# A change to a kernel

A Trainium2 kernel in Tile. Each change is traced through the code before it is run; then its result is given, and at the end why.

## The inputs

From the reference program:

~~~python
kernel_name = 'mk_sandwich_d1_jaxref_r4_8b3aa0'
~~~

The reference program's inputs, by name, type and shape:

~~~text
L0_attn_x: float32 [4, 1024, 256]
L0_attn_Wq: float32 [256, 256]
L0_attn_bq: float32 [256]
L0_attn_Wk: float32 [256, 256]
L0_attn_bk: float32 [256]
L0_attn_Wv: float32 [256, 256]
L0_attn_bv: float32 [256]
L0_attn_Wp: float32 [256, 256]
L0_attn_bp: float32 [256]
L0_ffn_w1_w: float32 [1024, 256]
L0_ffn_w1_s: float32 [1024]
L0_ffn_w2_w: float32 [1024, 256]
L0_ffn_w2_s: float32 [1024]
L0_ffn_h1_w: float32 [1024, 1024]
L0_ffn_h1_s: float32 [1024]
L0_ffn_h2_w: float32 [1024, 1024]
L0_ffn_h2_s: float32 [1024]
L0_ffn_w3_w: float32 [256, 1024]
L0_ffn_w3_s: float32 [256]
~~~

## The kernel

This version passes the check below. Parts that the changes do not touch are left out, as marked.

~~~python
from contextlib import ExitStack
import concourse.bass as bass
import concourse.tile as tile
from concourse import mybir
from concourse._compat import with_exitstack
from concourse.masks import make_identity
F32 = mybir.dt.float32
F32R = mybir.dt.float32r
I32 = mybir.dt.int32
AF = mybir.ActivationFunctionType
# ... lines 11 to 16 stand in the diff
@with_exitstack
def sandwich_kernel(
    ctx: ExitStack,
    tc: tile.TileContext,
    x: bass.AP,
    wqT: bass.AP,
    bq: bass.AP,
    wkT: bass.AP,
    bk: bass.AP,
    wvT: bass.AP,
    bv: bass.AP,
    wpT: bass.AP,
    bp: bass.AP,
    w1T: bass.AP,
    s1: bass.AP,
    w2T: bass.AP,
    s2: bass.AP,
    h1T: bass.AP,
    sh1: bass.AP,
    h2T: bass.AP,
    sh2: bass.AP,
    w3T: bass.AP,
    s3: bass.AP,
    out: bass.AP,
):
    nc = tc.nc
    B, T, C = x.shape
    F = w1T.shape[1]
    KC = C // P
    NF = F // P
    DH = C // HEADS
    NG = HEADS // 4
    NT = T // P
    NQ = T // 512
    SCALE = DH ** -0.5
    assert DH == 16 and T == 1024 and C == 256
    const = ctx.enter_context(tc.tile_pool(name="const", bufs=1))
    small = ctx.enter_context(tc.tile_pool(name="small", bufs=4))
    x_sb = const.tile([P, B, NT, C], F32, tag="x", name="x_sb")
    def load_x(b, sl):
        nc.sync.dma_start(x_sb[:, b, sl, :], x[b].rearrange("(n p) c -> p n c", p=P)[:, sl, :])
    for i in range(2):
        load_x(0, bass.ts(i, NT // 2))
    ident = const.tile([P, P], F32, tag="ident", name="ident")
    make_identity(nc, ident)
    s1_sb = const.tile([P, NF], F32, tag="s1", name="s1_sb")
    s2_sb = const.tile([P, NF], F32, tag="s2", name="s2_sb")
    sh1_sb = const.tile([P, NF], F32, tag="sh1", name="sh1_sb")
    sh2_sb = const.tile([P, NF], F32, tag="sh2", name="sh2_sb")
    s3_bc = const.tile([P, C], F32, tag="s3", name="s3_bc")
    w1_sb = const.tile([P, KC, F], F32R, tag="w1", name="w1_sb")
    w2_sb = const.tile([P, KC, F], F32R, tag="w2", name="w2_sb")
    h1a_sb = const.tile([P, NF // 2, F], F32R, tag="h1a", name="h1a_sb")
    fxnT_sb = [
        const.tile([P, KC, 512], F32R, tag=f"fxnT{i}", name=f"fxnT{i}_sb") for i in range(2)
    ]
    flag_sb = const.tile([1, 1], I32, tag="flag", name="flag_sb")
    wp_sb = const.tile([P, KC, C], F32, tag="wp", name="wp_sb")
    bz_bc = const.tile([P, C], F32, tag="bz", name="bz_bc")
    yT_last = const.tile([P, KC, 512], F32, tag="yTl", name="yT_last")
    row_ones_t = const.tile([1, P], F32, tag="row_ones_t", name="row_ones_t")
    nc.vector.memset(row_ones_t, 1.0)
    mhalf = const.tile([P, NT], F32, tag="mhalf", name="mhalf")
    nc.gpsimd.memset(mhalf, -0.5)
    def rstd(var, n, tag):
        ve = small.tile([P, n], F32, tag=f"ve{n}", name=f"ve_{tag}")
        nc.gpsimd.tensor_scalar(ve, var, EPS, None, ALU.add)
        rs = small.tile([P, n], F32, tag=f"rsp{n}", name=f"rsp_{tag}")
        nc.gpsimd.tensor_tensor(rs, ve, mhalf[:, :n], ALU.pow)
        return rs
    def stats(zs, tag):
        n = len(zs)
        mv = small.tile([P, n, 2], F32, tag=f"mvp{n}", name=f"mvp_{tag}")
        for i, z in enumerate(zs):
            st = small.tile([P, 6], F32, tag="bnst", name=f"bnstp_{tag}_{i}")
            nc.vector.bn_stats(st, z)
            nc.vector.bn_aggr(mv[:, i, :], st)
        return mv, rstd(mv[:, :, 1], n, tag)
# ... lines 95 to 103 stand in the diff
        bq_sb = ac.tile([P, KC], F32, tag="bq", name="bq_sb")
        bk_sb = ac.tile([P, KC], F32, tag="bk", name="bk_sb")
        avg = ac.tile([P, P], F32, tag="avg", name="avg")
        nc.vector.memset(avg, 1.0 / C)
        row_ones = ac.tile([P, 1], F32, tag="row_ones", name="row_ones")
        nc.vector.memset(row_ones, 1.0)
        ones_r = ac.tile([P, P], F32R, tag="ones_r", name="ones_r")
        nc.vector.tensor_scalar(ones_r, ident, 0.0, 1.0, ALU.mult, ALU.add)
        negmax = ac.tile([P, 4, 4, 32], F32, tag="negmax", name="negmax")
        nc.gpsimd.memset(negmax, 0.0)
        a2 = actx.enter_context(tc.tile_pool(name="a2", bufs=2))
        a3 = actx.enter_context(tc.tile_pool(name="a3", bufs=5))
        raw_w = {}
        for name, w in (("q", wqT), ("k", wkT), ("v", wvT), ("p", wpT)):
            raw_w[name] = a3.tile([P, 2, KC, C], F32, tag="e", name=f"raw_{name}")
            nc.scalar.dma_start(raw_w[name][:, 0], w.rearrange("(k p) o -> p k o", p=P))
        bv_cols = a3.tile([P, KC + 1, P], F32, tag="e", name="bv_cols", padded_shape=[P, 8, P])
        for dst, src in ((bq_sb, bq), (bk_sb, bk), (bv_cols[:, KC, 0:KC], bv)):
            nc.scalar.dma_start(dst, src)
        nc.scalar.dma_start(bz_bc, bp.partition_broadcast(P))
        warm = ac.tile([P, 1], F32, tag="warm", name="warm")
        nc.scalar.activation(warm, row_ones, AF.Exp)
        alpha_of = {}
# ... lines 127 to 141 stand in the diff
            nc.vector.tensor_add(sgn, w, sgn)
            for i in range(KC):
                nc.vector.tensor_mul(dst[:, i, :], sgn[:, i, :], alpha[:, :C])
        def projection_bias():
# ... lines 146 to 158 stand in the diff
            nc.sync.dma_start(s3_bc, s3.partition_broadcast(P))
        LEAD = 2
        STEPS = NT
        BLOCKS = B * NG * NQ
        total = BLOCKS * STEPS
# ... lines 164 to 173 stand in the diff
            def measure(half):
                tiles = range(half * NT // 2, (half + 1) * NT // 2)
                mv_of[half] = stats([x_sb[:, b, n, :] for n in tiles], f"x{b}_{half}")
            def norm(half, engine):
                mv, rs = mv_of.pop(half)
                xn = a2.tile([P, NT // 2, C], F32, tag="xn", name=f"xn_{b}_{half}")
                for i in range(NT // 2):
                    engine.tensor_scalar(
                        xn[:, i, :], x_sb[:, b, half * NT // 2 + i, :], mv[:, i, 0:1],
                        rs[:, i : i + 1], ALU.subtract, ALU.mult,
                    )
                xn_of[half] = xn
# ... lines 186 to 214 stand in the diff
                measure(h)
                norm(h, nc.gpsimd)
            return (
                [lambda h=h: ahead(h) for h in range(2)],
                [lambda h=h, k=k: turn(h, k) for h in range(2) for k in range(KC)],
                [lambda m=m: value(m) for m in range(NT // 2)],
            )
        def group_jobs(grp):
            b, c = divmod(grp, KC)
            def part(is_q, j, engine=nc.gpsimd):
                w, tag = (wq_sb, "q") if is_q else (wk_sb, "k")
                if j == 0:
                    pieces_of[grp, is_q] = [
# ... lines 228 to 244 stand in the diff
            if grp == 0:
                return part
            return [lambda i=i, j=j: part(i, j) for i in (True, False) for j in range(NQ)]
        def spread(u, queues=(nc.sync,)):
            grp, i = divmod(u, 2)
            q_of[u] = [
                a2.tile([P, T], F32R, tag=f"qs{n}", name=f"qs{n}_{u}") for n in range(2)
            ]
            k_of[u] = a2.tile([P, T], F32R, tag="ks", name=f"ks_{u}")
            for g in (2, 3, 0, 1):
                rows = slice(64 * i + 16 * g, 64 * i + 16 * g + 16)
                for half in range(2):
                    to = slice(32 * g + 16 * half, 32 * g + 16 * half + 16)
                    for dst, src in (
                        (q_of[u][0], pieces_of[grp, True][0]),
                        (q_of[u][1], pieces_of[grp, True][1]),
                        (k_of[u], pieces_of[grp, False][half]),
                    ):
                        queue = queues[half % len(queues)]
                        queue.dma_start(dst[to, :].bitcast(F32), src[rows, :].bitcast(F32))
# ... lines 265 to 282 stand in the diff
                z = z_of[b, half]
                mv, rs = stats([z[:, i, :] for i in range(NT // 2)], f"z{b}_{half}")
                for i in range(NT // 2):
                    n = half * NT // 2 + i
                    nc.gpsimd.tensor_scalar(
                        z[:, i, :], z[:, i, :], mv[:, i, 0:1], rs[:, i : i + 1],
                        ALU.subtract, ALU.mult,
                    )
                    nc.gpsimd.tensor_add(x_sb[:, b, n, :], x_sb[:, b, n, :], z[:, i, :])
            return [lambda m=m: project(m) for m in range(2)] + [finish]
        def middle_input():
            st = {}
            def norm():
                tiles = [x_sb[:, 0, i, :] for i in range(4)]
                mv, rs = stats(tiles, "m0")
                st["xn"] = a2.tile([P, NT // 2, C], F32, tag="xn", name="xn_m0")
                for i, t in enumerate(tiles):
                    nc.gpsimd.tensor_scalar(
                        st["xn"][:, i, :], t, mv[:, i, 0:1], rs[:, i : i + 1],
# ... lines 302 to 335 stand in the diff
            nc.vector.tensor_tensor(full, nm[:, :, 0, :], nm[:, :, 1, :], ALU.min)
            high = small.tile([P, 4, 4], F32R, tag="nmhigh", name=f"nmhigh_{blk}")
            nc.vector.tensor_copy(high, full)
# ... lines 339 to 353 stand in the diff
            rows = slice(32 * g, 32 * g + 32)
            if n < 2:
# ... lines 356 to 367 stand in the diff
                    y_of[blk][32 * g : 32 * g + 32, cols],
                    v_of[b][:, n, :, :].rearrange("p h d -> p (h d)")[
                        :, bass.ds((4 * g4 + g) * (DH + 1), 32)
                    ],
                    e_of[s][g // 2][:, g % 2, cols],
# ... lines 373 to 378 stand in the diff
            if g4 == 0:
                yT_of[b, qb] = (
# ... lines 381 to 388 stand in the diff
                yn[:, :, 0:DH], yt[:, :, 0:DH],
                r.unsqueeze(2).to_broadcast([P, 16, DH]), ALU.mult,
            )
            yq = yt.rearrange("p c f -> p (c f)")
            nc.vector.transpose(yq, yn.rearrange("p c f -> p (c f)"))
            for g in range(4):
# ... lines 395 to 402 stand in the diff
            at = b * NG * NQ * STEPS + first
# ... lines 404 to 423 stand in the diff
            place((total - 16 + k, 1), lambda k=k, turn=turn: turn(k))
        for b in range(1, B):
            place((40 * b - 39, 0), lambda b=b: load_x(b, slice(0, NT)))
        raw_of = {}
        bits = ac.tile([P, 512], I32, tag="bits", name="bits")
        nc.gpsimd.memset(bits, 0)
        def weight_jobs():
            loads, stay, pass_by = [], [], []
            for dst, src in ((w1_sb, w1T), (w2_sb, w2T), (h1a_sb, h1T[0 : F // 2, :])):
                sv = src.rearrange("(k p) o -> p k o", p=P)
                for k in range(0, sv.shape[1], 2):
                    loads.append(
                        lambda to=dst[:, k : k + 2, :], frm=sv[:, k : k + 2, :]:
                        nc.gpsimd.dma_start(to, frm)
                    )
                for k in range(sv.shape[1]):
                    stay += [dst[:, k, bass.ts(j, 512)] for j in range(F // 512)]
            for src in (h1T[F // 2 : F, :], h2T, w3T):
                sv = src.rearrange("(k p) o -> p k o", p=P)
                width = min(512, sv.shape[2])
                n = 512 // width
                for k in range(0, sv.shape[1], n):
                    pass_by += [
                        sv[:, k : k + n, bass.ts(j, width)] for j in range(sv.shape[2] // width)
                    ]
            def gather(w):
                nc.vector.tensor_tensor(bits, bits, w.bitcast(I32), ALU.bitwise_or)
            def load(i):
                if i < len(pass_by):
                    raw_of[i] = a2.tile([P, 512], F32, tag="wraw", name=f"wraw_{i}", bufs=1)
                    nc.sync.dma_start(
                        raw_of[i].rearrange("p (k o) -> p k o", o=pass_by[i].shape[2]), pass_by[i]
                    )
            def take(i):
                gather(raw_of.pop(i))
                load(i + 1)
            def decide():
                nc.vector.tensor_scalar(bits, bits, 0xFFF, None, ALU.bitwise_and)
# ... lines 462 to 470 stand in the diff
                + [lambda i=i: take(i) for i in range(len(pass_by))]
                + [decide]
            )
# ... lines 474 to 481 stand in the diff
        measure, norm, turn, value = batch_jobs(0)
        part = group_jobs(0)
        magnitudes("q")
        magnitudes("k")
        nc.vector.tensor_scalar(bq_sb, bq_sb, SCALE, None, ALU.mult)
        measure(0)
        measure(1)
        norm(0, nc.vector)
        binarize("q", wq_sb)
        for k in range(KC):
            turn(0, k)
        part(True, 0)
        norm(1, nc.vector)
        for k in range(KC):
            turn(1, k)
        binarize("k", wk_sb)
        part(True, 1, nc.vector)
        part(False, 0, nc.vector)
        part(False, 1, nc.vector)
        magnitudes("v")
        spread(0, (nc.sync, nc.scalar))
        binarize("v", wv_sb)
        place((first, 0), lambda: magnitudes("p"))
        place((first + 1, 0), lambda: binarize("p", wp_sb))
        place((first + 2, 0), projection_bias)
        for m in range(NT // 2):
            place((first + 3 + m, 0), lambda m=m: value(m))
        place((4, 0), load_scales)
        for s in range(first, total + 2):
            a = s - first
            second = 0 <= s < total
# ... lines 513 to 542 stand in the diff
        nc.scalar.activation(warm, row_ones, AF.Silu)
    def mlp(tag, low_too):
        with ExitStack() as fctx:
            def pool(name, bufs, **space):
                return fctx.enter_context(
                    tc.tile_pool(name=name + tag, bufs=bufs, reuse_waits="tile", **space)
                )
            fw = pool("fw", 1)
            f2 = pool("f2", 2)
            fctx.enter_context(tc.manual_schedule())
            ps_f = pool("ps_f", 5, space=PSUM)
            ps_o = pool("ps_o", 3, space=PSUM)
            blocks = B * T // 512
            per_batch = T // 512
            h1b_sb = fw.tile([P, NF // 2, F], F32R, tag="h1b", name="h1b_sb" + tag)
            h2_sb = fw.tile([P, NF, F], F32R, tag="h2", name="h2_sb" + tag)
            w3_sb = fw.tile([P, NF, C], F32R, tag="w3", name="w3_sb" + tag)
            w1_w, w2_w, h1_w, h2_w, w3_w = (
                (w1_sb,), (w2_sb,), (h1a_sb, h1b_sb), (h2_sb,), (w3_sb,)
            )
            def rows(w, k):
                n = w[0].shape[1]
                return w[k // n][:, k % n, :]
            def half_k(name, dtype=F32):
                return f2.tile([P, 512], dtype, tag="t", name=name, bufs=4)
            def pair_c(name):
                return f2.tile([P, 2, C], F32, tag="z", name=name)
            def fetch(raw, wT, ks, cols):
                raw = raw.rearrange("p (k o) -> p k o", o=cols.stop - cols.start)
                n = ks.stop - ks.start
                nc.sync.dma_start(
                    raw[:, :n, :], wT.rearrange("(k p) o -> p k o", p=P)[:, ks, cols]
                )
                return raw[:, :n, :]
            for dst, wT, parts in (
                (h1b_sb, h1T[F // 2 : F, :], 2), (h2_sb, h2T, 4), (w3_sb, w3T, 1)
            ):
                n = dst.shape[1] // parts
                for i in range(parts):
                    ks = bass.ts(i, n)
                    nc.gpsimd.dma_start(
                        dst[:, ks, :], wT.rearrange("(k p) o -> p k o", p=P)[:, ks, :]
                    )
            if low_too:
                for w in (w1_w, w2_w, h1_w, h2_w, w3_w):
                    for t in w:
                        for k in range(t.shape[1]):
                            nc.vector.tensor_copy(t[:, k, :], t[:, k, :].bitcast(F32))
            def low_piece(w, wT, ks, cols, name):
                raw = fetch(half_k("raw_" + name), wT, ks, cols)
                lo = half_k("low_" + name, F32R).rearrange(
                    "p (k o) -> p k o", o=cols.stop - cols.start
                )[:, : ks.stop - ks.start, :]
                for k in range(ks.start, ks.stop):
                    i = k - ks.start
                    nc.vector.tensor_sub(
                        lo[:, i, :], raw[:, i, :], rows(w, k)[:, cols].bitcast(F32)
                    )
                return lo
            def split(hi, lo, full):
                nc.vector.tensor_copy(hi, full)
                nc.vector.tensor_sub(lo, full, hi.bitcast(F32))
            def pieces(name):
                return [
                    f2.tile([P, NF, 512], F32R, tag=f"h{i}", name=f"{name}_{i}") for i in range(2)
                ]
            def tokens(blk, i):
                b, j = divmod(blk, per_batch)
                return x_sb[:, b, 4 * j + i, :]
            def products(w, wT, src, cs, name, done):
                n_k = len(w) * w[0].shape[1]
                out = {}
                def run(c, ks):
                    if c not in out:
                        out[c] = ps_f.tile([P, 512], F32, tag="f", name=f"{name}_{c}")
                    cols = slice(P * c, P * c + P)
                    lo = None
                    for k in ks:
                        if low_too and k % 4 == 0:
                            lo = low_piece(
                                w, wT, slice(k, min(k + 4, n_k)), cols, f"{name}_{c}_{k}"
                            )
                        ws = [rows(w, k)[:, cols]] + ([lo[:, k % 4, :]] if low_too else [])
                        for i, wk in enumerate(ws):
# ... lines 627 to 635 left out
                for c in cs:
                    run(c, range(n_k - 2, n_k) if c in head else range(n_k))
                    done(c, out.pop(c))
            xn_of, xnT_of_blk = {}, {}
            warm2 = f2.tile([P, 1], F32, tag="warm", name="warm" + tag, bufs=1)
            def norm(blk):
                mv, rs = stats([tokens(blk, i) for i in range(4)], f"f{tag}{blk}")
                xn_of[blk] = [pair_c(f"fxn{tag}_{blk}_{i}") for i in range(2)]
                for i in range(4):
                    nc.gpsimd.tensor_scalar(
                        xn_of[blk][i // 2][:, i % 2, :], tokens(blk, i), mv[:, i, 0:1],
                        rs[:, i : i + 1], ALU.subtract, ALU.mult,
                    )
            def turn(blk):
                xnT = fxnT_sb
                for k in range(KC):
                    tr = ps_o.tile([P, 512], F32, tag="o", name=f"ftr{tag}_{blk}_{k}")
                    for i in range(4):
                        nc.tensor.transpose(
                            tr[:, bass.ts(i, P)],
                            xn_of[blk][i // 2][:, i % 2, bass.ts(k, P)], ident,
                        )
                    split(xnT[0][:, k, :], xnT[1][:, k, :], tr)
                xnT_of_blk[blk] = xnT
            def hidden(blk, name, w, wT, scale, src, beside):
                dst = pieces(f"{name}{tag}_{blk}")
                def done(c, ps):
                    g = half_k(f"{name}f{tag}_{blk}_{c}")
                    nc.scalar.activation(g, ps, AF.Gelu, scale=scale[:, c : c + 1])
                    split(dst[0][:, c, :], dst[1][:, c, :], g)
                    for job in beside.get(c, ()):
                        job()
                products(w, wT, src, list(range(NF)), f"{name}{tag}_{blk}", done)
                return dst
            def gated(blk):
                xnT = xnT_of_blk.pop(blk)
                h = pieces(f"h{tag}_{blk}")
                gates = {}
                def gate(c, ps):
                    gates[c] = half_k(f"gate{tag}_{blk}_{c}")
                    nc.scalar.activation(gates[c], ps, AF.Silu, scale=s1_sb[:, c : c + 1])
                products_of = []
                def pieces_behind():
                    c, g = products_of.pop(0)
                    split_act(h[0][:, c, :], h[1][:, c, :], g)
                def split_act(hi, lo, full):
                    nc.scalar.copy(hi, full)
                    rests.append((hi, lo, full))
                rests = []
                def up(c, ps):
                    g = half_k(f"hf{tag}_{blk}_{c}")
                    nc.vector.scalar_tensor_tensor(
                        g, ps, s2_sb[:, c : c + 1], gates.pop(c), ALU.mult, ALU.mult
                    )
                    products_of.append((c, g))
                    rest()
                def rest():
                    for hi, lo, full in rests:
                        nc.vector.tensor_sub(lo, full, hi.bitcast(F32))
                    rests.clear()
                for c in range(NF):
                    products(w1_w, w1T, xnT, [c], f"p1{tag}_{blk}", gate)
                    if products_of:
                        pieces_behind()
                    products(w2_w, w2T, xnT, [c], f"p2{tag}_{blk}", up)
                pieces_behind()
                rest()
                nc.scalar.activation(warm2, s3_bc[:, 0:1], AF.Gelu)
                return h
            def down(blk, g2):
                zs = [pair_c(f"fz{tag}_{blk}_{i}") for i in range(2)]
                z = [zs[i // 2][:, i % 2, :] for i in range(4)]
                out_ps = {}
                def run(i, ks):
                    if i not in out_ps:
                        out_ps[i] = ps_o.tile([P, 512], F32, tag="o", name=f"fzp{tag}_{blk}_{i}")
                    lo = None
                    for k in ks:
                        if low_too and k % 2 == 0:
                            lo = low_piece(
                                w3_w, w3T, slice(k, k + 2), slice(0, C), f"w3{tag}_{blk}_{i}_{k}"
                            )
                        ws = [w3_sb[:, k, :]] + ([lo[:, k % 2, :]] if low_too else [])
                        for n, wk in enumerate(ws):
                            for j in range(2):
                                nc.tensor.matmul(
                                    out_ps[i][:, :C], g2[j][:, k, bass.ts(i, P)], wk,
# ... lines 723 to 730 left out
                for i in range(4):
                    run(i, range(NF - 2, NF) if i in head else range(NF))
                    nc.vector.tensor_mul(z[i], out_ps[i][:, :C], s3_bc)
                    if at_end and i == 2:
                        first = stats(z[:3], f"fz{tag}{blk}")
                def measure():
                    return stats(z, f"fz{tag}{blk}")
                def finish(mv, rs):
# ... lines 739 to 743 left out
                    nc.sync.dma_start(
                        out[b, bass.ts(j, 512), :].rearrange("(n p) c -> p n c", p=P),
                        x_sb[:, b, bass.ts(j, 4), :],
# ... lines 747 to 750 left out
                for i in range(4):
                    mv, rs = first if i < 3 else last
# ... lines 753 to 756 left out
                    engine = nc.gpsimd if i < 3 else nc.vector
                    engine.tensor_add(tokens(blk, i), tokens(blk, i), z[i])
# ... lines 759 to 762 left out
            def last_projection():
                zps = []
                for m in range(2):
                    zp = ps_o.tile([P, 512], F32, tag="o", name=f"zp{tag}_{m}")
                    for i in range(2):
                        to = zp[:, bass.ts(i, C)]
                        nc.tensor.matmul(to, row_ones_t, bz_bc[0:1, :], start=True, stop=False)
                        for k in range(KC):
                            nc.tensor.matmul(
                                to, yT_last[:, k, bass.ts(2 * m + i, P)], wp_sb[:, k, :],
                                start=False, stop=(k == KC - 1),
                            )
                        zps.append(to)
                mv, rs = stats(zps, f"z{tag}")
                zs = [pair_c(f"z{tag}_{i}") for i in range(2)]
                for i, zp in enumerate(zps):
                    z = zs[i // 2][:, i % 2, :]
                    nc.vector.tensor_scalar(
                        z, zp, mv[:, i, 0:1], rs[:, i : i + 1], ALU.subtract, ALU.mult
                    )
                    to = x_sb[:, B - 1, NT // 2 + i, :]
                    nc.gpsimd.tensor_add(to, to, z)
            xnT_of_blk[0] = fxnT_sb
# ... lines 786 to 801 left out
    few = nc.values_load(flag_sb)
# ... lines 803 to 806 left out
def kernel(**inputs):
# ... lines 808 to 816 left out
    ins = [
# ... lines 818 to 830 left out
    for i, v in enumerate(ins):
        name = f"in_{i}_dram"
        arrays[name] = np.ascontiguousarray(v)
        args.append(
            nc.dram_tensor(name, v.shape, mybir.dt.from_np(v.dtype), kind="ExternalInput").ap()
        )
    args.append(
# ... lines 838 to 843 left out
~~~

## The check

Each version is built for the chip and then run in the instruction-level simulator with its race detector on. The run must end, and the outputs must be finite and agree with the reference within bounds. A version can fail by a data race, a semaphore race, a deadlock, NaN or inf, wrong values, a read of memory that it has not written, or a refusal by the build. The simulator fills memory that was never written with NaN and refuses most reads of bytes that still belong to an earlier tile. Tile gives a tile its slot at its first write; tiles of one tag take their slots in the order in which the code first writes them, while other ready work may be reordered; a deadlock over slots is found when the kernel is built.

## Change 1, to the kernel above

~~~diff
--- before.py
+++ after.py
@@ -11,6 +11,7 @@
 ALU = mybir.AluOpType
 AX = mybir.AxisListType
 PSUM = bass.MemoryType.PSUM
+SYNC = mybir.DependencyInfo(mybir.DependencyClass.Sync, mybir.DependencyReason.DATA)
 P = 128
 HEADS = 16
 EPS = 1e-5
@@ -95,9 +96,34 @@
     with ExitStack() as actx:
         ac = actx.enter_context(tc.tile_pool(name="ac", bufs=1))
         actx.enter_context(tc.manual_schedule())
-        ps_a = actx.enter_context(tc.tile_pool(name="ps_a", bufs=2, space=PSUM))
-        ps_b = actx.enter_context(tc.tile_pool(name="ps_b", bufs=3, space=PSUM))
-        ps_y = actx.enter_context(tc.tile_pool(name="ps_y", bufs=1, space=PSUM))
+        ps = actx.enter_context(tc.tile_pool(name="ps", bufs=1, space=PSUM))
+        through = ps.tile([P, 7, 512], F32, tag="through", name="through")
+        taken = [0]
+        written, read = ({i: [] for i in range(7)} for _ in range(2))
+        def bank():
+            taken[0] += 1
+            return taken[0] % 7
+        def state(access, engine, after, others, operands=()):
+            for other in others:
+                tc.declare_no_dep(
+                    access.ins, group=other, keep=[*after, *operands], reason="another bank"
+                )
+            for earlier in after:
+                tc.add_manual_dep(access.ins, earlier.name, SYNC, reason="the same bank")
+            tc.add_to_no_dep_group(engine, access.ins)
+            return access.ins
+        def put(b, access, operands=()):
+            state(access, "PE", read[b], ("ACT", "DVE"), operands)
+            if read[b]:
+                written[b].clear()
+                read[b] = []
+            written[b].append(access.ins)
+        def got(banks, engine, access, for_pe=False):
+            others = [o for o in ("PE", "ACT", "DVE") if o != engine and not (for_pe and o == "PE")]
+            after = [i for b in banks for i in written[b]]
+            for b in banks:
+                read[b].append(access.ins)
+            return state(access, engine, after, others)
         wq_sb = ac.tile([P, KC, C], F32, tag="wq", name="wq_sb")
         wk_sb = ac.tile([P, KC, C], F32, tag="wk", name="wk_sb")
         wv_sb = ac.tile([P, KC, C], F32, tag="wv", name="wv_sb")
@@ -127,15 +153,16 @@
         def magnitudes(name):
             w, mag = raw_w[name][:, 0], raw_w[name][:, 1]
             nc.scalar.activation(mag, w, AF.Abs)
-            alpha_of[name] = ps_b.tile([P, 512], F32, tag="b", name=f"alpha_ps_{name}")
+            t = alpha_of[name] = bank()
             for i in range(KC):
-                nc.tensor.matmul(
-                    alpha_of[name][:, :C], avg, mag[:, i, :], start=(i == 0), stop=(i == KC - 1)
-                )
+                put(t, nc.tensor.matmul(
+                    through[:, t, :C], avg, mag[:, i, :], start=(i == 0), stop=(i == KC - 1)
+                ))
         def binarize(name, dst):
             w, sgn = raw_w[name][:, 0], raw_w[name][:, 1]
             alpha = a2.tile([P, 512], F32, tag="full", name=f"alpha_{name}")
-            nc.vector.tensor_copy(alpha[:, :C], alpha_of.pop(name)[:, :C])
+            t = alpha_of.pop(name)
+            got([t], "DVE", nc.vector.tensor_copy(alpha[:, :C], through[:, t, :C]))
             nc.vector.tensor_scalar(sgn, w, 0.0, None, ALU.is_lt)
             nc.vector.scalar_tensor_tensor(sgn, w, 0.0, sgn, ALU.is_gt, ALU.subtract)
             nc.vector.tensor_sub(sgn, sgn, w)
@@ -146,13 +173,13 @@
             nc.vector.tensor_copy(
                 bv_cols[:, 0:KC, :], bv_cols[:, KC, 0:KC].unsqueeze(2).to_broadcast([P, KC, P])
             )
-            bias_ps = ps_b.tile([P, 512], F32, tag="b", name="bias_ps")
+            t = bank()
             for i in range(KC):
-                nc.tensor.matmul(
-                    bias_ps[:, :C], bv_cols[:, i, :], wp_sb[:, i, :],
+                put(t, nc.tensor.matmul(
+                    through[:, t, :C], bv_cols[:, i, :], wp_sb[:, i, :],
                     start=(i == 0), stop=(i == KC - 1),
-                )
-            nc.vector.tensor_add(bz_bc, bz_bc, bias_ps[:, :C])
+                ))
+            got([t], "DVE", nc.vector.tensor_add(bz_bc, bz_bc, through[:, t, :C]))
         def load_scales():
             for dst, src in ((s1_sb, s1), (s2_sb, s2), (sh1_sb, sh1), (sh2_sb, sh2)):
                 nc.sync.dma_start(dst, src)
@@ -164,10 +191,9 @@
         pieces_of, q_of, k_of, nmT_of, v_of, xnT_of, yT_of, nm_of, e_of, y_of = (
             {} for _ in range(10)
         )
+        xnT_by, nmT_by = {b: [] for b in range(B)}, {}
         yn = ac.tile([P, 16, 32], F32, tag="yn", name="yn")
         nc.gpsimd.memset(yn, 1.0)
-        def b_tile(name):
-            return ps_b.tile([P, 512], F32, tag="b", name=name)
         def batch_jobs(b):
             xn_of = {}
             mv_of = {}
@@ -186,29 +212,31 @@
             def turn(half, k):
                 if (half, k) == (0, 0):
                     xnT_of[b] = ac.tile([P, KC, T], F32, tag="xnT", name=f"xnT_{b}")
-                tr = b_tile(f"xtr_{b}_{half}_{k}")
+                t = bank()
                 for i in range(NT // 2):
-                    nc.tensor.transpose(
-                        tr[:, bass.ts(i, P)], xn_of[half][:, i, bass.ts(k, P)], ident
-                    )
-                nc.scalar.copy(xnT_of[b][:, k, bass.ts(half, 512)], tr)
+                    put(t, nc.tensor.transpose(
+                        through[:, t, bass.ts(i, P)], xn_of[half][:, i, bass.ts(k, P)], ident
+                    ))
+                xnT_by[b].append(got([t], "ACT", nc.scalar.copy(
+                    xnT_of[b][:, k, bass.ts(half, 512)], through[:, t, :]
+                ), for_pe=True))
             def value(m):
                 if m == 0:
                     v_of[b] = a2.tile([P, NT, HEADS + 1, DH + 1], F32, tag="v", name=f"v_{b}")
                     nc.gpsimd.memset(v_of[b][:, :, :, DH], 1.0)
                     nc.gpsimd.memset(v_of[b][:, :, HEADS, 0:DH], 1.0)
-                vp = b_tile(f"vp_{b}_{m}")
+                t = bank()
                 for i in range(2):
                     for k in range(KC):
-                        nc.tensor.matmul(
-                            vp[:, bass.ts(i, C)],
+                        put(t, nc.tensor.matmul(
+                            through[:, t, bass.ts(i, C)],
                             xnT_of[b][:, k, bass.ts(2 * m + i, P)], wv_sb[:, k, :],
                             start=(k == 0), stop=(k == KC - 1),
-                        )
-                nc.scalar.copy(
+                        ), xnT_by[b])
+                got([t], "ACT", nc.scalar.copy(
                     v_of[b][:, 2 * m : 2 * m + 2, 0:HEADS, 0:DH],
-                    vp.rearrange("p (n h d) -> p n h d", n=2, d=DH),
-                )
+                    through[:, t, :].rearrange("p (n h d) -> p n h d", n=2, d=DH),
+                ))
             if b == 0:
                 return measure, norm, turn, value
             def ahead(h):
@@ -228,17 +256,18 @@
                         ac.tile([P, T], F32R, tag=f"{tag}{i}", name=f"{tag}{i}_{grp}")
                         for i in range(2)
                     ]
-                pp = b_tile(f"pp_{grp}_{is_q}_{j}")
+                t = bank()
                 for k in range(KC):
-                    nc.tensor.matmul(
-                        pp, w[:, k, bass.ts(c, P)], xnT_of[b][:, k, bass.ts(j, 512)],
+                    put(t, nc.tensor.matmul(
+                        through[:, t, :], w[:, k, bass.ts(c, P)],
+                        xnT_of[b][:, k, bass.ts(j, 512)],
                         start=(k == 0), stop=(k == KC - 1),
-                    )
+                    ), xnT_by[b])
                 full = a2.tile([P, 512], F32, tag="full", name=f"full_{grp}_{is_q}_{j}")
-                nc.scalar.activation(
-                    full, pp, AF.Identity, bias=(bq_sb if is_q else bk_sb)[:, c : c + 1],
-                    scale=SCALE if is_q else 1.0,
-                )
+                got([t], "ACT", nc.scalar.activation(
+                    full, through[:, t, :], AF.Identity,
+                    bias=(bq_sb if is_q else bk_sb)[:, c : c + 1], scale=SCALE if is_q else 1.0,
+                ))
                 hi, lo = (t[:, bass.ts(j, 512)] for t in pieces_of[grp, is_q])
                 engine.tensor_copy(hi, full)
                 engine.tensor_sub(lo, full, hi.bitcast(F32))
@@ -265,18 +294,20 @@
         z_of = {}
         def project_jobs(b, half):
             def project(m):
-                zp = b_tile(f"zp_{b}_{half}_{m}")
+                t = bank()
                 for i in range(2):
                     for k in range(KC):
-                        nc.tensor.matmul(
-                            zp[:, bass.ts(i, C)],
+                        put(t, nc.tensor.matmul(
+                            through[:, t, bass.ts(i, C)],
                             yT_of[b, half][:, k, bass.ts(2 * m + i, P)], wp_sb[:, k, :],
                             start=(k == 0), stop=(k == KC - 1),
-                        )
+                        ))
                 if m == 0:
                     z_of[b, half] = a2.tile([P, NT // 2, C], F32, tag="xn", name=f"z_{b}_{half}")
                 z = z_of[b, half][:, 2 * m : 2 * m + 2, :]
-                nc.scalar.copy(z, zp.rearrange("p (n c) -> p n c", n=2))
+                got([t], "ACT", nc.scalar.copy(
+                    z, through[:, t, :].rearrange("p (n c) -> p n c", n=2)
+                ))
                 for i in range(2):
                     nc.gpsimd.tensor_add(z[:, i, :], z[:, i, :], bz_bc)
             def finish():
@@ -302,34 +333,35 @@
                         ALU.subtract, ALU.mult,
                     )
             def turn(k):
-                tr = b_tile(f"mtr0_{k}")
+                t = bank()
                 for i in range(4):
-                    nc.tensor.transpose(
-                        tr[:, bass.ts(i, P)], st["xn"][:, i, bass.ts(k, P)], ident
-                    )
-                nc.scalar.copy(fxnT_sb[0][:, k, :], tr)
-                nc.vector.tensor_sub(fxnT_sb[1][:, k, :], tr, fxnT_sb[0][:, k, :].bitcast(F32))
+                    put(t, nc.tensor.transpose(
+                        through[:, t, bass.ts(i, P)], st["xn"][:, i, bass.ts(k, P)], ident
+                    ))
+                hi, lo = (f[:, k, :] for f in fxnT_sb)
+                got([t], "ACT", nc.scalar.copy(hi, through[:, t, :]))
+                got([t], "DVE", nc.vector.tensor_sub(lo, through[:, t, :], hi.bitcast(F32)))
             return norm, turn
         def first_tile(a):
             blk, i = divmod(a, STEPS)
             return blk // NQ, blk, i // 2, i % 2
-        def first_pass(a, s, pair, n):
+        def first_pass(a, g, t, n):
             u, blk, n4, j = first_tile(a)
-            q = q_of[u][n]
             qt = (blk % NQ) * 4 + n4
-            for h in range(2):
-                rows = slice(32 * (2 * pair + h), 32 * (2 * pair + h) + 32)
-                nc.tensor.matmul(
-                    s[:, h, :], q[rows, bass.ts(qt, P)], k_of[u][rows, bass.ts(j, 512)],
-                    start=(n == 0), stop=(n == 1),
-                )
-        def first_max(a, s, pair):
+            rows = slice(32 * g, 32 * g + 32)
+            put(t, nc.tensor.matmul(
+                through[:, t, :], q_of[u][n][rows, bass.ts(qt, P)],
+                k_of[u][rows, bass.ts(j, 512)], start=(n == 0), stop=(n == 1),
+            ))
+        def first_max(a, banks, pair):
             u, blk, n4, j = first_tile(a)
             if blk not in nm_of:
                 nm_of[blk] = a2.tile([P, 4, 2, 4], F32, tag="nm", name=f"nm_{blk}")
-            nc.vector.tensor_reduce(
-                nm_of[blk][:, n4, j, 2 * pair : 2 * pair + 2], s, AX.X, ALU.max, negate=True
-            )
+            lo, hi = banks
+            got(banks, "DVE", nc.vector.tensor_reduce(
+                nm_of[blk][:, n4, j, 2 * pair : 2 * pair + 2],
+                through[:, lo : hi + 1 : hi - lo, :], AX.X, ALU.max, negate=True,
+            ))
         def combine(blk):
             nm = nm_of.pop(blk)
             full = small.tile([P, 4, 4], F32, tag="nmfull", name=f"nmfull_{blk}")
@@ -339,15 +371,17 @@
             nc.vector.tensor_copy(negmax[:, :, :, 0], high.bitcast(F32))
             nc.vector.tensor_sub(negmax[:, :, :, 1], full, high.bitcast(F32))
         def shift(blk):
-            tr = ps_a.tile([P, 2, 512], F32, tag="a", name=f"mtr_{blk}")
+            t = bank()
             for i in range(4):
-                nc.tensor.transpose(
-                    tr[:, 0, bass.ts(i, P)],
+                put(t, nc.tensor.transpose(
+                    through[:, t, bass.ts(i, P)],
                     negmax[:, i, :, :].rearrange("p g j -> p (g j)"),
                     ident,
-                )
+                ))
             nmT_of[blk] = a2.tile([P, 512], F32R, tag="nmT", name=f"nmT_{blk}")
-            nc.scalar.copy(nmT_of[blk], tr[:, 0, :])
+            nmT_by[blk] = got(
+                [t], "ACT", nc.scalar.copy(nmT_of[blk], through[:, t, :]), for_pe=True
+            )
         def second_pass(s, g, t, n):
             blk, kt = divmod(s, STEPS)
             u, qb = divmod(blk, NQ)
@@ -356,12 +390,15 @@
                 lhs, rhs = k_of[u][rows, bass.ts(kt, P)], q_of[u][n][rows, bass.ts(qb, 512)]
             else:
                 lhs, rhs = ones_r[rows, :], nmT_of[blk][rows, :]
-            nc.tensor.matmul(t, lhs, rhs, start=(n == 0), stop=(n == 2))
+            put(
+                t, nc.tensor.matmul(through[:, t, :], lhs, rhs, start=(n == 0), stop=(n == 2)),
+                [nmT_by[blk]] if n == 2 else [],
+            )
         def attend(s, part):
             blk, n = divmod(s, STEPS)
             b, g4 = divmod(blk // NQ, NG)
             if n == 0 and part == 0:
-                y_of[blk] = ps_y.tile([P, 512], F32, tag="y", name=f"y_{blk}")
+                y_of[blk] = ps.tile([P, 512], F32, tag="y", name=f"y_{blk}")
             cols = bass.ts(part, 256)
             for g in range(4):
                 nc.tensor.matmul(
@@ -373,6 +410,10 @@
                     start=(n == 0 and part == 0), stop=(n == STEPS - 1),
                     skip_group_check=True,
                 )
+        yt_of = {}
+        def turn_y(blk):
+            yt_of[blk] = a2.tile([P, 16, 32], F32, tag="yt", name=f"yt_{blk}")
+            nc.vector.transpose(yt_of[blk].rearrange("p c f -> p (c f)"), y_of.pop(blk))
         def divide(blk):
             u, qb = divmod(blk, NQ)
             b, g4 = divmod(u, NG)
@@ -381,8 +422,7 @@
                     ac.tile([P, KC, 512], F32, tag=f"yT{qb}", name=f"yT{qb}_{b}")
                     if (b, qb) != (B - 1, NQ - 1) else yT_last
                 )
-            yt = a2.tile([P, 16, 32], F32, tag="yt", name=f"yt_{blk}")
-            nc.vector.transpose(yt.rearrange("p c f -> p (c f)"), y_of.pop(blk))
+            yt = yt_of.pop(blk)
             r = a2.tile([P, 16], F32, tag="r", name=f"r_{blk}")
             nc.vector.reciprocal(r, yt[:, :, DH])
             nc.vector.tensor_tensor(
@@ -395,8 +435,11 @@
                 to = slice(64 * (g4 % 2) + DH * g, 64 * (g4 % 2) + DH * g + DH)
                 nc.sync.dma_start(yT_of[b, qb][to, g4 // 2, :], yq[32 * g : 32 * g + DH, :])
         jobs = {}
-        def place(at, job):
+        beside_pe = []
+        def place(at, job, on_pe=False):
             jobs.setdefault(at, []).append(job)
+            if on_pe:
+                beside_pe.append(at)
         first = -STEPS - LEAD
         for b in range(1, B):
             norms, turns, values = batch_jobs(b)
@@ -404,20 +447,20 @@
             for i, job in enumerate(norms):
                 place((at - 26 + 2 * i, 0), job)
             for i, job in enumerate(turns):
-                place((at - 18 + i // 2, i % 2), job)
+                place((at - 18 + i // 2, i % 2), job, True)
             for i, job in enumerate(values):
-                place((at + 4 + i // 2, i % 2), job)
+                place((at + 4 + i // 2, i % 2), job, True)
         for u in range(1, B * NG):
             at = u * NQ * STEPS + first
             if u % 2 == 0:
                 for job, when in zip(group_jobs(u // 2), (-14, -12, -10, -8)):
-                    place((at + when, 1), job)
+                    place((at + when, 1), job, True)
             place((at - 6, 0), lambda u=u: spread(u))
         for b in range(B):
             for half in range(2 if b < B - 1 else 1):
                 at = (((b + 1) * NG - 1) * NQ + half + 1) * STEPS + (4, 8)[half]
                 for i, job in enumerate(project_jobs(b, half)):
-                    place((at + i, 1), job)
+                    place((at + i, 1), job, i < 2)
         norm, turn = middle_input()
         place((total - 20, 0), norm)
         for k in range(KC):
@@ -462,9 +505,10 @@
                 some = ac.tile([P, 1], F32, tag="some", name="some")
                 nc.vector.tensor_reduce(some, bits, AX.X, ALU.max)
                 nc.vector.tensor_scalar(some, some, 0.0, None, ALU.is_gt)
-                fl = b_tile("flag_ps")
-                nc.tensor.matmul(fl[0:1, 0:1], some, row_ones, start=True, stop=True)
-                nc.vector.tensor_copy(flag_sb, fl[0:1, 0:1])
+                t = bank()
+                fl = through[0:1, t, 0:1]
+                put(t, nc.tensor.matmul(fl, some, row_ones, start=True, stop=True))
+                got([t], "DVE", nc.vector.tensor_copy(flag_sb, fl))
             return loads, (
                 [lambda w=w: gather(w) for w in stay[:-1]]
                 + [lambda: (gather(stay[-1]), load(0))]
@@ -474,8 +518,10 @@
         loads, gathers = weight_jobs()
         for i, job in enumerate(loads):
             place((34 + 2 * i, 0), job)
-        for i, job in enumerate(gathers):
-            place((50 + 4 * i, 1), job)
+        at = 44
+        for job in gathers:
+            at, slot = min((k for k in beside_pe if at + 3 <= k[0] <= at + 5), default=(at + 4, 1))
+            place((at, slot), job)
         def run_jobs(s, slot):
             for job in jobs.pop((s, slot), ()):
                 job()
@@ -513,30 +559,41 @@
             if second:
                 e_of[s] = []
             for half in range(2):
-                bt = []
+                second_of, first_of = [], []
                 if second:
                     e_of[s].append(a3.tile([P, 2, 512], F32, tag="e", name=f"e_{s}_{half}"))
-                    bt = [(g, b_tile(f"sb_{s}_{g}")) for g in (2 * half, 2 * half + 1)]
+                    second_of = [(g, bank()) for g in (2 * half, 2 * half + 1)]
                 if a < total:
-                    at_ = ps_a.tile([P, 2, 512], F32, tag="a", name=f"sa_{a}_{half}")
+                    banks = [bank() for _ in range(2)]
+                    late = banks[1]
+                    banks.sort()
+                    first_of = [(2 * (1 - half) + i, t, t == late) for i, t in enumerate(banks)]
+                    first_of.sort(key=lambda f: f[2])
                 for n in range(3):
-                    for g, t in bt:
+                    for g, t in second_of[:1]:
                         second_pass(s, g, t, n)
-                    if a < total and n < 2:
-                        first_pass(a, at_, 1 - half, n)
-                for g, t in bt:
-                    nc.scalar.activation(e_of[s][half][:, g % 2, :], t, AF.Exp)
+                    for g, t, begin in first_of:
+                        if 0 <= n - begin < 2:
+                            first_pass(a, g, t, n - begin)
+                    for g, t in second_of[1:]:
+                        second_pass(s, g, t, n)
+                for g, t in second_of:
+                    got([t], "ACT", nc.scalar.activation(
+                        e_of[s][half][:, g % 2, :], through[:, t, :], AF.Exp
+                    ))
                 if a < total:
-                    first_max(a, at_, 1 - half)
+                    first_max(a, banks, 1 - half)
                 if 0 <= s - 1 < total:
                     attend(s - 1, half)
+                if half == 0 and s > STEPS and s % STEPS == 1:
+                    divide(s // STEPS - 1)
                 run_jobs(s, half)
             if a < total and a % STEPS == STEPS - 1:
                 combine(a // STEPS)
             if a >= STEPS and a % STEPS == 0 and a // STEPS - 1 < BLOCKS:
                 shift(a // STEPS - 1)
             if s >= STEPS and s % STEPS == 0:
-                divide(s // STEPS - 1)
+                turn_y(s // STEPS - 1)
         for at in sorted(jobs):
             for job in jobs[at]:
                 job()
~~~

### Trace

**Step 1. Hunks in order.**
- A `SYNC` constant is added.
- `ps_a` (2×2 banks), `ps_b` (3) and `ps_y` (1) become one pool with `through` [P,7,512] and tag `y`. `bank`, `state`, `put` and `got` are added.
- `magnitudes`, `binarize` and `projection_bias` take banks of `through`.
- `turn`, `value`, `part` and `project` do the same, with `xnT_by` as kept operands.
- The middle `turn(k)` has an ACT read and a DVE read of one bank.
- `first_pass` works per head, and `first_max` reads two banks with a stepped slice.
- `shift` and `second_pass` use `nmT_by`.
- `turn_y` is split from `divide`.
- `place` gains `beside_pe`; the gathers move; `decide` uses a bank.
- The main loop has a new matmul order.

**Step 2. Space.** `through` is 7 × 2 KiB = 14 KiB per partition. Tag `y` adds 2 KiB at bufs=1, giving 16 KiB, which is all of PSUM. Each matmul stays within one 512-column bank. The sum closes exactly.

**Step 3. Could a bank be taken again before its reader is written in the code?** `bank()` gives 1,2,3,4,5,6,0.
- Prologue: alpha q=1, k=2, turns 3 and 4, part 5, turns 6 and 0. `binarize("k")` reads 2 before the next takes, parts 1, 2, 3. Bank 1 was read by `binarize("q")`. Alpha v is 4 and is read before anything follows.
- At s=first, half 0 takes two banks, the job `magnitudes("p")` one, half 1 two, and half 0 of the next step two. `binarize("p")` then reads: four takes lie between, fewer than seven.
- In a middle step each half takes four and reads all four before its jobs. Each job reads its own bank.

No unread bank is overwritten.

**Step 4. PE reuse of a bank.** `put` passes `after = read[b]`, so the first matmul of a new use waits for every recorded reader. It then empties the list. The later matmuls of that use follow it on PE, where matmuls start and complete in order according to the Trainium skill's TensorE page. WAR on PSUM closes.

**Step 5. Which PE operands come from instructions in the dropped groups?** `put` drops dependencies on ACT and DVE members except the kept ones.
- xnT is written by grouped ACT copies. `value` and `part` pass `xnT_by[b]`.
- nmT is written by a grouped ACT copy. `second_pass` passes `[nmT_by[blk]]` at n==2, the only n that reads it.
- Weights come from ungrouped vector work, q and k from DMA, yT from DMA.
- `attend` reads e and v, written by grouped ACT, but is not wrapped in `put`, so its tracked dependencies remain.

PE operands close. The presence of `operands` also shows what the group call does: it removes an operand dependency unless that dependency is named.

**Step 6. WAR of ACT outputs against PE.** xnT and nmT use `for_pe=True`. Each z but the last takes an `xn` slot whose earlier readers are grouped transposes; the last takes the slot of an earlier z, whose readers are ungrouped and stay tracked. The z copy waits for a later PE matmul, and in-order PE completion covers the earlier ones. The `full` slot's earlier readers, `tensor_mul`, `tensor_copy` and `tensor_sub`, are ungrouped and stay tracked. This closes.

**Step 7. Operands of ACT and DVE consumers inside `got`.** `got` has no operand argument. Its list is `others = [o for o in ("PE", "ACT", "DVE") if o != engine and ...]`, and it keeps only `after`, the PE writers in `written[b]`. Each use is checked for a read of the other engine's grouped output.
- `binarize` writes alpha and reads only PSUM.
- `projection_bias` reads bz_bc from a DMA.
- `part` reads bq_sb or bk_sb, which have no grouped writer.
- `first_max` and the Exp read only PSUM.
- The flag copy reads only PSUM.
- The middle turn is different: `got([t], "ACT", nc.scalar.copy(hi, through[:, t, :]))`, then `got([t], "DVE", nc.vector.tensor_sub(lo, through[:, t, :], hi.bitcast(F32)))`.

**Step 8. The middle turn followed by hand.** Take k=0 with bank t.
- Four transposes make `written[t]` four entries long.
- The ACT copy writes `fxnT_sb[0][:, 0, :]`. Its waits are on the four PE instructions. `add_to_no_dep_group("ACT", ...)` then enters it in ACT.
- The DVE subtract reads `fxnT_sb[0][:, 0, :]`. `others` is ["PE", "ACT"], and `keep` is the four transposes with no operands. `declare_no_dep(..., group="ACT", keep=...)` therefore removes its dependency on the copy, both for bank t and for `hi`. `add_manual_dep` adds only PE edges.

Could another edge order them? The two calls are adjacent in `turn`, with no DVE instruction between to wait on ACT. `read[t]` holds the copy, but only a later `put` consults it. Earlier DVE waits concern earlier ACT work. So the subtract may start as soon as the transposes end, together with the copy. k=1 repeats this.

Two accesses are left unordered: ACT's write of `hi` against DVE's read of it, and the two reads of bank t. The PSUM page states that a ScalarE read with a VectorE read of one bank and quadrant collides too. In the old code, tracking on `tr` and `fxnT_sb` ordered both.

**Step 9. `first_max` slice.** Banks sorted (0,6) give `0:7:6`, banks 0 and 6. Adjacent (3,4) gives `3:5:1`. A pair (6,0) is sorted, and `late` remembers the later one, so `begin` delays it by one n. n=0..2 covers both passes for each. The head index follows the sorted position, and so does the output column. The slice is consistent.

**Step 10. `turn_y` and `divide`.** At s=8 `turn_y(0)` runs after `attend(7)`. At s=9 half 0, `attend(8, 0)` writes a new y tile, whose slot waits for the transpose, and then `divide(0)` runs. At s=total `turn_y` takes the last block, and at s=total+1 `divide` follows; the range ends there. `yt_of` is written before it is popped. No cycle shows.

**Step 11. Moved gathers.** `min(...)` picks a PE job key within at+3..at+5, else (at+4, 1), so each key exceeds the last. Jobs past the loop run in the trailing loop. Order of load, take and decide holds.

**Step 12. Weighing.** Banks, schedule and PE operands hold. The one open place is the middle turn's subtract, which has lost its edge to the ACT copy that produces its operand and reads the same bank. It is unordered on every schedule, whichever values result. The body of `declare_no_dep` is not printed, so its exact reach is read from how the code uses it. The forecast is a race on `fxnT_sb[0]`, with the bank conflict beside it.

Verdict before the run: it fails with a data race (chance of passing: 30 in 100).

### Result

The version failed with a data race.

~~~text
PsumBankConflict: PSUM bank conflict (core 0): Activation READ(through_95) and the earlier DVE READ(through_95) both use PSUM bank 3, partitions 0-31, and nothing orders them: the earlier instruction is DVE instruction #960 and engine Activation is only synchronized with DVE instructions through #957.
Prior Instruction I-11075 : DVE TensorTensor wait:S[PE_49]>=7199 out=[dt.float32r@fxnT1_sb_78_set:[[1024, 128], [1, 512]]] in=[dt.float32@through_95_set+1536:[[3584, 128], [1, 512]], dt.float32@fxnT0_sb_77_set:[[1024, 128], [1, 512]]] op=AluOpType.subtract  update:S[DVE_49]++1
Current Instruction I-11074 : ACT TensorCopy wait:S[PE_49]>=7199 out=[dt.float32r@fxnT0_sb_77_set:[[1024, 128], [1, 512]]] in=[dt.float32@through_95_set+1536:[[3584, 128], [1, 512]]]  update:S[Activation_49]++1
~~~

## Trying a fix

Step 8 found this fault: DVE I-11075 and ACT I-11074 both wait only for PE_49 >= 7199, use bank 3 of `through_95`, and meet on `fxnT0_sb_77`. `got` must keep the copy as an operand of the subtract. No other printed `got` consumer reads a grouped operand of another engine.

~~~diff
--- before.py
+++ after.py
@@ -119,10 +119,10 @@
                 read[b] = []
             written[b].append(access.ins)
-        def got(banks, engine, access, for_pe=False):
+        def got(banks, engine, access, for_pe=False, operands=()):
             others = [o for o in ("PE", "ACT", "DVE") if o != engine and not (for_pe and o == "PE")]
             after = [i for b in banks for i in written[b]]
             for b in banks:
                 read[b].append(access.ins)
-            return state(access, engine, after, others)
+            return state(access, engine, after, others, operands)
         wq_sb = ac.tile([P, KC, C], F32, tag="wq", name="wq_sb")
         wk_sb = ac.tile([P, KC, C], F32, tag="wk", name="wk_sb")
@@ -340,6 +340,8 @@
                     ))
                 hi, lo = (f[:, k, :] for f in fxnT_sb)
-                got([t], "ACT", nc.scalar.copy(hi, through[:, t, :]))
-                got([t], "DVE", nc.vector.tensor_sub(lo, through[:, t, :], hi.bitcast(F32)))
+                copied = got([t], "ACT", nc.scalar.copy(hi, through[:, t, :]))
+                got([t], "DVE", nc.vector.tensor_sub(
+                    lo, through[:, t, :], hi.bitcast(F32)
+                ), operands=[copied])
             return norm, turn
         def first_tile(a):
~~~

The tracked edge from the copy to the subtract survives, so it orders both the read of `hi` and the two reads of the bank. The next `put` still waits for both readers. The edge runs forward in the code, so it adds no cycle, and no space changes. The risk is a second missing edge later in the kernel, or that `keep` reaches less than its use in `put` suggests. Chance of passing: 84 in 100.

The patched version passed the check.

The run confirms that the middle turn passes once the subtract keeps its dependency on the copy; the patched version was not run on a chip. The patch cures the fault. It gives up only an overlap of the two reads that the subtract's need of `hi` rules out anyway. The shared banks, `put` and the new matmul order all stay. The printed code shows no other place to mend.

## Why change 1 failed

Two rules decide the case. The subtract may not read `hi` before the copy has written it. By the PSUM page of the Trainium skill, ScalarE and VectorE reads of one bank and quadrant at the same time collide, and colliding reads mostly return wrong data.

Before the change, the tracked tile `tr` and `fxnT_sb` ordered the pair. On trn2 the two reads could collide in this way, and `hi` could be read stale as well; not run.

The trace in hindsight. The forecast was right. Step 8 decided it: `keep` held only the four transposes, and `add_manual_dep` added only PE edges. It inferred the reach of `declare_no_dep`, whose body is not printed; the failing run, and the pass of the patched version with the copy in `keep`, bear that out.

Two steps are false. Step 7's "Each use is checked" leaves out four `got` calls: those in the batch `turn`, `value`, `project` and `shift`. Each reads only PSUM, so the finding stands. Step 1 says that `turn`, `value`, `part` and `project` have `xnT_by` as kept operands; only `value` and `part` pass it, `turn` fills it and `project` passes no operands, as step 5 has it for `value` and `part`.

Step 12 put the race on `fxnT_sb[0]` first; the message names the bank conflict. The patched version orders both, since the subtract waits for the copy.

To carry over. When tracked dependencies are replaced by hand-kept edges, check these two things among others, such as the WAR of step 6. Any two engines that access one bank and quadrant, reads included, must be ordered by some path of edges, in either order. Every operand that another engine writes, in whatever memory, must still be ordered after its writer. Here one edge, from the copy to the subtract, does both.
